# A change to a kernel

A Trainium2 kernel in raw Bass for eight cores. Each change is traced through the code before it is run; then its result is given, and at the end why.

## The inputs

From the reference program:

~~~python
kernel_name = 'mk_macaron_d1_jaxref_1024_40c268'
def setup_inputs(seed: int = 0):
    np.random.seed(seed)
    _w = jnp.asarray
    def _L0_attn_setup():
        import math
        import jax, jax.numpy as jnp
        import numpy as np
        D = 1024
        B, L = (4, 4096)
        def _linear(x, W, b):
            return jnp.einsum('bld,ed->ble', x, W) + b
        def _ma_k_activation(x, k=0.02):
            x = x / math.sqrt(x.shape[-1])
            return jax.nn.sigmoid(x * k)
        def _ma_q_activation(x):
            x = -x / math.sqrt(x.shape[-1])
            return -jnp.where(x >= 0, x, 0.02 * x)
        key = jax.random.key(seed)
        ks = jax.random.split(key, 9)
        s = 1.0 / math.sqrt(D)
        return {'x': jax.random.normal(ks[0], (B, L, D), dtype=jnp.float32), 'Wq1': jax.random.uniform(ks[1], (D, D), jnp.float32, -s, s), 'bq1': jax.random.uniform(ks[2], (D,), jnp.float32, -s, s), 'Wk1': jax.random.uniform(ks[3], (D, D), jnp.float32, -s, s), 'bk1': jax.random.uniform(ks[4], (D,), jnp.float32, -s, s), 'Wk2': jax.random.uniform(ks[5], (D, D), jnp.float32, -s, s), 'bk2': jax.random.uniform(ks[6], (D,), jnp.float32, -s, s), 'Wproj': jax.random.uniform(ks[7], (D, D), jnp.float32, -s, s), 'bproj': jax.random.uniform(ks[8], (D,), jnp.float32, -s, s)}
    _L0_attn_in = _L0_attn_setup()
    def _L0_ffn_setup():
        import jax, jax.numpy as jnp
        import numpy as np
        HIDDEN = 1024
        INNER = 4096
        def _weight_quant(w):
            scale = 1.0 / jnp.clip(jnp.mean(jnp.abs(w)), 1e-05)
            wq = jnp.clip(jnp.round(w * scale), -1.0, 1.0) / scale
            return w + jax.lax.stop_gradient(wq - w)
        def _act_quant(x):
            scale = 127.0 / jnp.clip(jnp.max(jnp.abs(x), axis=-1, keepdims=True), 1e-05)
            xq = jnp.clip(jnp.round(x * scale), -128.0, 127.0) / scale
            return x + jax.lax.stop_gradient(xq - x)
        def _bitlinear(x, w):
            return jnp.einsum('bsi,oi->bso', _act_quant(x), _weight_quant(w))
        key = jax.random.key(seed)
        k0, k1, k2, k3 = jax.random.split(key, 4)
        x = jax.random.normal(k0, (4, 2048, HIDDEN), dtype=jnp.float32)
        w_gate = jax.random.normal(k1, (INNER, HIDDEN), dtype=jnp.float32) / np.sqrt(HIDDEN)
        w_up = jax.random.normal(k2, (INNER, HIDDEN), dtype=jnp.float32) / np.sqrt(HIDDEN)
        w_down = jax.random.normal(k3, (HIDDEN, INNER), dtype=jnp.float32) / np.sqrt(INNER)
        return {'x': x, 'w_gate': w_gate, 'w_up': w_up, 'w_down': w_down}
    _L0_ffn_in = _L0_ffn_setup()
    _d = {
        "L0_attn_x": _L0_attn_in["x"],
        "L0_attn_Wq1": _L0_attn_in["Wq1"],
        "L0_attn_bq1": _L0_attn_in["bq1"],
        "L0_attn_Wk1": _L0_attn_in["Wk1"],
        "L0_attn_bk1": _L0_attn_in["bk1"],
        "L0_attn_Wk2": _L0_attn_in["Wk2"],
        "L0_attn_bk2": _L0_attn_in["bk2"],
        "L0_attn_Wproj": _L0_attn_in["Wproj"],
        "L0_attn_bproj": _L0_attn_in["bproj"],
        "L0_ffn_w_gate": _L0_ffn_in["w_gate"],
        "L0_ffn_w_up": _L0_ffn_in["w_up"],
        "L0_ffn_w_down": _L0_ffn_in["w_down"],
    }
    _x0 = _d["L0_attn_x"]
    _d["L0_attn_x"] = jax.random.normal(jax.random.fold_in(jax.random.key(seed), 1), (8, 4096, 1024), dtype=_x0.dtype)
    del _x0
    return _d
~~~

## The kernel

This version passes the check below. Parts that the changes do not touch are left out, as marked.

~~~python
import numpy as np
from contextlib import ExitStack
import concourse.bass as bass
import concourse.mybir as mybir
from concourse.bass_utils import run_bass_kernel_spmd
F32 = mybir.dt.float32
I32 = mybir.dt.int32
BF16 = mybir.dt.bfloat16
FP8 = mybir.dt.float8e4
AF = mybir.ActivationFunctionType
ALU = mybir.AluOpType
AXX = mybir.AxisListType.X
# ... lines 13 to 17 left out
D = 1024
# ... lines 19 to 22 left out
RING = (28, 36)
KB = 1024
# ... lines 25 to 34 left out
class Queue:
# ... lines 36 to 40 left out
    def wait_ge(self, sig, key):
        v = sig.value(key)
        if self.passed.get(sig, 0) >= v:
            return
        self.passed[sig] = v
        if self.open is not None:
            self.e.wait_ge(*self.open)
        self.open = (sig.h, v)
        if not self.attach:
            self.flush()
# ... lines 51 to 54 left out
    def run(self, ins):
        if self.open is not None:
            ins.wait_op(self.open[0], self.open[1], "sem-ge")
            self.open = None
        return ins
    def then_inc(self, ins, sig, key):
        self.run(ins).then_inc(sig.h, sig.step)
        sig.n += sig.step
        sig.now[key] = sig.n
# ... lines 64 to 148 left out
def emit(nc, st, L, counts):
    NC = L // CT
    NA = L // AT
# ... lines 152 to 163 left out
    bpr = nc.dram_tensor("bpr", [D], F32, kind="ExternalInput")
    x1_hbm = nc.dram_tensor("x1s", [L, D], F32, kind="Internal")
    tern_hbm = [nc.dram_tensor(f"tern{i}", [128, 32768], FP8, kind="Internal") for i in range(3)]
    wdf_hbm = nc.dram_tensor("wdf", [128, 57344], FP8, kind="Internal")
    src_of = [x_hbm, x1_hbm]
    dst_of = [x1_hbm, y_hbm]
    te, ve, se, ge, sy = nc.tensor, nc.vector, nc.scalar, nc.gpsimd, nc.sync
    T, V, S, G, Y = Queue(te, False), Queue(ve, True), Queue(se, True), Queue(ge, False), Queue(sy, False)
    def sig(name, step=1):
        return Signal(st, nc, name, counts, step)
    t_mean, t_dg, t_mx, t_spread, t_qx = sig("t_mean"), sig("t_dg"), sig("t_mx"), sig("t_spread"), sig("t_qx")
    t_gate, t_up, t_down = sig("t_gate"), sig("t_up"), sig("t_down")
    t_turn, t_proj, t_out = sig("t_turn"), sig("t_proj"), sig("t_out")
    v_small, v_bank7, v_gate, v_h, v_max = sig("v_small"), sig("v_bank7"), sig("v_gate"), sig("v_h"), sig("v_max")
    v_tq, v_evac, v_qx, v_tern = sig("v_tq"), sig("v_evac"), sig("v_qx"), sig("v_tern")
    v_kv, v_scank, v_scankv, v_mix, v_scan2 = sig("v_kv"), sig("v_scank"), sig("v_scankv"), sig("v_mix"), sig("v_scan2")
    s_out, v_comb = sig("s_out"), sig("v_comb")
    s_aq, s_sx, g_form, v_fm = sig("s_aq"), sig("s_sx"), sig("g_form"), sig("v_fm")
    t_seven = sig("t_seven")
    d_fm = [sig(f"d_fm{i}", 16) for i in range(3)]
    d_wdf = [sig(f"d_wdf{i}", 16) for i in range(4)]
    d_copy = [sig(f"d_cp{i}", 16) for i in range(3)]
    d_wd = [sig(f"d_wd{i}", 16) for i in range(4)]
    s_abs, s_mag, s_tern, s_xd, s_bank6 = sig("s_abs"), sig("s_mag"), sig("s_tern"), sig("s_xd"), sig("s_bank6")
    s_silu, s_habs, s_round = sig("s_silu"), sig("s_habs"), sig("s_round")
    s_norm, s_vb, s_k, s_q, s_k2, s_rec = (sig("s_norm"), sig("s_vb"), sig("s_k"), sig("s_q"), sig("s_k2"),
                                           sig("s_rec"))
# ... lines 191 to 197 stand in the diff
    d_add = [sig(f"d_add{i}", 16) for i in range(2)]
    d_slot = [sig(f"d_sl{i}", 16) for i in range(16)]
    d_keep = [sig(f"d_keep{i}", 16) for i in range(2)]
    d_w = [sig(f"d_w{i}", 16) for i in range(5)]
    d_xt = [sig(f"d_xt{i}", 16) for i in range(4)]
    d_rw = [sig(f"d_rw{i}", 16) for i in range(8)]
    def at(name, shape, dt, off):
        assert BASE + off + int(np.prod(shape[1:])) * mybir.dt.size(dt) <= 229344, name
        return nc.alloc_sbuf_tensor_at(name, shape, dt, offset=BASE + off)
    O_WG, O_WU, O_WD = 0, 32 * KB, 64 * KB
    WG = at("wg8", [128, 8, INNER], FP8, O_WG)
    WU = at("wu8", [128, 8, INNER], FP8, O_WU)
    WD = at("wd8", [128, 32, D], FP8, O_WD)
    O_H = 96 * KB
    hring = at("hring", [128, RING[0] * 2, CT], F32, O_H)
    hring2 = at("hring2", [128, RING[1] * 2, CT], F32, O_WD + 16 * KB)
    hs = [[h[:, 2 * i:2 * i + 2, :] for i in range(n)] for h, n in zip((hring, hring2), RING)]
    hq = [hring[:, 2 * i, :].bitcast(BF16).rearrange("p (a b) -> p a b", a=2) for i in range(RING[0])]
    hf = [hring2[:, 2 * i:2 * i + 2, :].rearrange("p a b -> p (a b)").bitcast(BF16) for i in range(RING[1])]
    WDF = [at(f"wdf{i}", [128, 4096], FP8, O_WD + i * 4096) for i in range(4)]
    o = O_H + RING[0] * 2048
    O_XR = o
    xr = [at(f"xr{i}", [128, D], F32, o + i * 4096) for i in range(2)]
    o += 8192
# ... lines 222 to 228 left out
    o += 4096
    s2b = [at(f"s2b{i}", [128, CT], F32, o + i * 1024) for i in range(2)]
    o += 2048
    O_KEEP = o
    xp = [at(f"xp{i}", [128, D], F32, o + i * 4096) for i in range(2)]
    o += 8192
    xd = at("xd", [128, D], F32, o)
    o += 4096
    qx = at("qx", [128, D], BF16, o)
    o += 2048
    aq = [at(f"aq{i}", [128, 8, CT], BF16, o + i * 4096) for i in range(2)]
    o += 8192
    O_AQ1 = o - 4096
    cgb = [at(f"cgb{i}", [128, CT], F32, o + i * 1024) for i in range(2)]
    o += 2048
    dg = at("dg", [128, 2, 128], F32, o)
    o += 1024
    ident = at("ident", [128, 128], F32, o)
    o += 512
    identb = at("identb", [128, 128], BF16, o)
    o += 256
    ones = at("ones", [128, 2, 128], F32, o)
    o += 1024
    sm = at("sm", [128, 320], F32, o)
# ... lines 253 to 262 stand in the diff
    c_2eps = sm[:, 1:2]
    c_nmag = sm[:, 2:3]
    wmean = [sm[:, 5 + 4 * m:6 + 4 * m] for m in range(3)]
    rsc = [sm[:, 6 + 4 * m:7 + 4 * m] for m in range(3)]
    cmb = [sm[:, 7 + 4 * m:8 + 4 * m] for m in range(3)]
    asum = [sm[:, 16 + 16 * m:32 + 16 * m] for m in range(3)]
    asr = sm[:, 64:65]
    stt_ = [sm[:, 66 + 12 * t:78 + 12 * t] for t in range(2)]
    mv = sm[:, 90:94].rearrange("p (t k) -> p t k", t=2)
    vep, yy, tt_, negm = sm[:, 94:96], sm[:, 96:98], sm[:, 98:100], sm[:, 100:102]
    cmax, pt1, rp = sm[:, 102:104], sm[:, 104:106], sm[:, 106:108]
    aqs, bqs, cgc = sm[:, 108:110], sm[:, 110:112], sm[:, 112:114]
    cus = [sm[:, 114 + 2 * i:116 + 2 * i] for i in range(2)]
    hm, hc, s2s = sm[:, 118:120], sm[:, 120:122], sm[:, 122:124]
    cdv = [sm[:, 124 + 2 * i:126 + 2 * i] for i in range(2)]
    bsb = sm[:, 128:152]
    kcc, kvc, s2c = sm[:, 152:160], sm[:, 160:168], sm[:, 168:176]
    oac, tqc = sm[:, 176:184], sm[:, 184:192]
    rs_tab = sm[:, 192:224]
    nm_tab = sm[:, 224:256]
    yst = [sm[:, 256 + 12 * t:268 + 12 * t] for t in range(2)]
    ymv = sm[:, 280:284].rearrange("p (t k) -> p t k", t=2)
    yve, yyy, ytt = sm[:, 284:286], sm[:, 286:288], sm[:, 288:290]
    ps = st.enter_context(nc.psum_tensor("ps", [128, 8, 512], F32))
    psb = ps[:, :, :].bitcast(BF16)
    def bank(b):
# ... lines 289 to 297 stand in the diff
    abs_scr = at("absscr", [128, 2048], BF16, O_XR + 8192)
    half = {}
    for k, off in ((15, O_XR), (10, O_H + 2 * 8192), (7, O_WD + 3 * 8192)):
        for i in range(2):
            half[k, i] = at(f"half{k}_{i}", [128, D], F32, off + i * 4096)
    d_half = {h: sig(f"d_hf{h[0]}_{h[1]}", 16) for h in half}
    wg_b = at("wgb", [128, 8, 2 * D], BF16, O_WG)
    wu_b = at("wub", [128, 8, 2 * D], BF16, O_WU)
    wk_t, wk2_t = wg_b[:, :, 0:D], wg_b[:, :, D:2 * D]
    wq_t, wp_t = wu_b[:, :, 0:D], wu_b[:, :, D:2 * D]
    OB = [at(f"ob{i}", [128, 8, AT], BF16, O_WD + i * 8192) for i in range(2)]
    OUT = [at(f"out{i}", [128, D], F32, O_WD + 16 * KB + i * 4096) for i in range(2)]
    OA = [at(f"oa{i}", [128, AT + 1], F32, O_XR + 16416 + i * 2080) for i in range(3)]
    KB_ = [at(f"kb{i}", [128, AT], F32, O_H + i * 2048) for i in range(3)]
    KV = [at(f"kv{i}", [128, AT], F32, O_H + 6144 + i * 2048) for i in range(3)]
    K2 = [at(f"kk{i}", [128, AT], F32, O_H + 12288 + i * 2048) for i in range(3)]
    EB = [at(f"eb{i}", [128, AT], F32, O_H + 18432 + 8224 + i * 2048) for i in range(2)]
    XNT = [at(f"xnt{i}", [128, 8, AT + 1], BF16, a) for i, a in enumerate((O_XR + 8192, O_H + 18432))]
    VBG = [at(f"vb{i}", [128, 4, AT], F32, a)
           for i, a in enumerate([O_H + (32 + 8 * i) * KB for i in range(3)] + [O_WD + 24 * KB])]
    TQ = [at(f"tqa{i}", [128, AT + 1], F32, a) for i, a in enumerate((O_XR, O_AQ1, O_XR + 4096))]
    XT = [at(f"xt{i}", [128, D], F32, O_KEEP + i * 4096) for i in range(4)]
    srcs = [wgt, wut, wdt]
    dsts = [WG, WU, WD]
    up_early = [(12, 4), (13, 5), (14, 6), (15, 7)]
# ... lines 323 to 335 left out
    def piece_src(m, j):
        if m < 2:
            ob, icg = divmod(j, 2)
            return bass.AP(srcs[m], icg * 4 * 128 * INNER + ob * 512,
                           [[INNER, 128], [128 * INNER, 4], [1, 512]])
        return bass.AP(srcs[m], j * 2 * 128 * D, [[D, 128], [128 * D, 2], [1, D]])
# ... lines 342 to 373 left out
                tern_done(q, 2, 5)
                q.wait_ge(v_tern, (2, "tile", 20))
                q.wait_ge(s_tern, (2, "tile", 21))
    FORMS = [(lambda j: j * 1536 + 1024, (0, 0), (1, 1), ALU.add),
             (lambda j: 24576 + j * 1024, (1, 0), (0, 0), ALU.subtract),
             (lambda j: 24576 + j * 1024 + 512, (0, 1), (1, 1), ALU.subtract),
             (lambda j: 40960 + j * 1024, (1, 0), (1, 1), ALU.add),
             (lambda j: 40960 + j * 1024 + 512, (0, 0), (0, 1), ALU.add)]
    def form_at(c, p):
        n = (c - 2) * NP + p
        return n // 2 if n >= 0 and n % 2 == 0 and n // 2 < 5 * NP else None
    def forms_saved(q):
        for i in range(3):
            q.wait_ge(d_fm[i], max(k for k in range(5 * NP) if k % 3 == i))
        for i in range(3):
            q.wait_ge(d_copy[i], 0)
    def down_bank(c, t2):
        return 0 if c == NC - 1 and t2 == 0 else 4
    def first_tq(q, s):
        if s == 1:
            q.wait_ge(t_up, (0, NC - 1, NP - 1))
        else:
            q.wait_ge(d_st[s // 2], (0, NC - 1, s // 2))
            q.wait_ge(v_small, ("ystat", NC - 1, s // 2, 1))
    def sync_program():
# ... lines 399 to 417 stand in the diff
            piece(1, j, k)
        for j, k in up_kept:
            if k >= 8:
                tern_done(Y, 0, k)
            else:
                Y.wait_ge(s_abs, (1, k + 8))
            piece(1, j, k)
        for j in range(16):
            tern_done(Y, 0, j)
        Y.then_inc(sy.dma_start(out=tern_hbm[0].ap(), in_=WG[:, :, :].rearrange("p a b -> p (a b)")), d_keep[0], 0)
        def again(j):
            if j in up_again:
                tern_done(Y, 1, j)
                piece(1, up_again[j], up_slot[j], (1, up_again[j], "again"))
        for j in range(4):
            again(j)
        def down_piece(i):
            j = dn_order[i]
            k = dn_slot[j]
            if i < 8:
                tern_done(Y, 1, {8: 6, 4: 12, 9: 7, 10: 8, 15: 11, 5: 13, 6: 14, 7: 15}[k])
            else:
                Y.wait_ge(s_abs, (2, dn_order[i - 8]))
            piece(2, j, k)
        def down_tile(n, before):
# ... lines 443 to 449 left out
            Y.then_inc(sy.dma_start(out=half[h][:, :], in_=wdt.ap()[n * 128:(n + 1) * 128, :]), d_half[h], n)
        for c in range(NC + 1):
            if c + 1 < NC:
                sync_prep(0, c + 1, only=0)
            for p in range(NP):
# ... lines 455 to 467 left out
                if c == 0:
# ... lines 469 to 474 left out
                    if p == 6:
                        for j in range(16):
                            tern_done(Y, 1, j)
                        Y.then_inc(sy.dma_start(out=tern_hbm[1].ap(), in_=WU[:, :, :].rearrange("p a b -> p (a b)")),
# ... lines 479 to 481 left out
                if c == 1 and p == 12:
                    for j in range(16):
                        tern_done(Y, 2, j)
                    for i in range(2):
                        Y.then_inc(sy.dma_start(out=wdf_hbm.ap()[:, 0:24576].rearrange("p (a b) -> p a b", a=16)
                                                [:, :, 512 * i:512 * i + 512],
                                                in_=WD[:, i:32:2, 512 * i:512 * i + 512]), d_copy[i], 0)
                    Y.then_inc(sy.dma_start(out=tern_hbm[2].ap(), in_=WD[:, :, :].rearrange("p a b -> p (a b)")),
                               d_copy[2], 0)
                if c == NC - 1 and p == 2:
                    for t4 in range(4):
                        sync_xt(0, t4)
                if c == NC and p == 9:
                    for t4 in range(4):
                        sync_xt(1, t4)
                k = form_at(*divmod(c * NP + p - 1, NP))
                if k is not None:
                    Y.wait_ge(v_fm, k)
                    o = FORMS[k % 5][0](k // 5)
                    Y.then_inc(sy.dma_start(out=wdf_hbm.ap()[:, o:o + 512], in_=fm[k % 3][:, :]), d_fm[k % 3], k)
# ... lines 502 to 536 left out
        for t2, hf_ in ((0, 0), (0, 1), (1, 0), (1, 1)):
            r0 = (NC - 1) * CT + t2 * 128
            Y.wait_ge(v_evac, (1, NC - 1, t2, hf_))
            Y.then_inc(sy.dma_start(out=y_hbm.ap()[r0:r0 + 128, hf_ * 512:hf_ * 512 + 512],
# ... lines 541 to 544 left out
    def sync_block(n):
# ... lines 546 to 550 left out
        Y.then_inc(sy.dma_start(out=WDF[n % 4][:, 0:w], in_=wdf_hbm.ap()[:, o:o + w]), d_wdf[n % 4], n)
    def sync_plain(i):
        Y.wait_ge(t_gate, (1, NC - 1, 4 * i + 3))
        Y.then_inc(sy.dma_start(out=WG[:, :, i * D:(i + 1) * D],
                                in_=tern_hbm[2].ap()[:, i * 8 * D:(i + 1) * 8 * D].rearrange("p (a b) -> p a b", a=8)),
                   d_wd[i], 0)
    def sync_prep(f, c, only=None):
        for t2 in range(2):
# ... lines 559 to 565 left out
            Y.then_inc(sy.dma_start(out=xp[t2][:, :], in_=src_of[f].ap()[r0:r0 + 128, :]), d_xp[t2], (f, c))
    def sync_resid(f, c):
        for t2 in range(2):
# ... lines 569 to 583 left out
            Y.then_inc(sy.dma_start(out=xr[t2][:, :], in_=src_of[f].ap()[r0:r0 + 128, :]), d_xr[t2], (f, c))
    def sync_store(f, c, t2):
        r0 = c * CT + t2 * 128
        Y.wait_ge(v_evac, (f, c, t2, 1) if f == 0 else (1, c, ("11", "22")[t2]))
        Y.then_inc(sy.dma_start(out=dst_of[f].ap()[r0:r0 + 128, :], in_=xr[t2][:, :]), d_st[t2], (f, c, t2))
# ... lines 589 to 594 left out
    def sync_xt(c, t4):
        ti = 4 * c + t4
# ... lines 597 to 600 left out
        else:
            Y.wait_ge(t_turn, (c - 1, 2 * t4 + 1))
        Y.wait_ge(d_st[ti % 2], (0, ti // 2, ti % 2))
        Y.then_inc(sy.dma_start(out=XT[t4][:, :], in_=x1_hbm.ap()[ti * 128:(ti + 1) * 128, :]), d_xt[t4], c)
    def sync_tern(m, q, dead):
        Y.wait_ge(*((t_out, (NA - 1, 7)) if dead is None else (t_proj, dead)))
        Y.wait_ge(d_keep[m], 0)
        Y.then_inc(sy.dma_start(out=(WG, WU)[m][:, :, q * D:(q + 1) * D],
# ... lines 609 to 623 left out
    def tensor_program():
# ... lines 625 to 633 left out
        def mean(m):
            T.wait_ge(v_small, ("asr", m))
            bank7(("mean", m))
            T.then_inc(te.matmul(out=ps[:, 7, 0:1], lhsT=ones[:, 0, :], rhs=asr, start=True, stop=True), t_mean, m)
        def spread(sig_, key):
            te.transpose(out=ps[:, 7, 0:128], in_=dg[:, 0, :], identity=ident[:, :])
            T.then_inc(te.transpose(out=ps[:, 7, 128:256], in_=dg[:, 1, :], identity=ident[:, :]), sig_, key)
        def prep(f, c, n):
# ... lines 642 to 645 left out
            if n in (12, 15):
# ... lines 647 to 649 left out
                for ic in range(8):
                    tp = te.transpose(out=psb[:, 6 if c == 0 else 6 + f, ic * 128:(ic + 1) * 128],
                                      in_=qx[:, ic * 128:(ic + 1) * 128], identity=identb[:, :])
                T.then_inc(tp, t_qx, (f, c, t2))
        def gate_up(f, c, p):
# ... lines 655 to 666 left out
            for t2 in range(2):
                i0 = (2 * p + t2) * 128
                for ic in range(8):
                    mm = te.matmul(out=ps[:, k, t2 * CT:(t2 + 1) * CT], lhsT=WG[:, ic, i0:i0 + 128],
# ... lines 671 to 681 left out
            for t2 in range(2):
                i0 = (2 * p + t2) * 128
                for ic in range(8):
                    mm = te.matmul(out=ps[:, 2 + k, t2 * CT:(t2 + 1) * CT], lhsT=WU[:, ic, i0:i0 + 128],
                                   rhs=aq[c % 2][:, ic, :], start=(ic == 0), stop=(ic == 7))
            T.then_inc(mm, t_up, (f, c, p))
        def down(c, t2, pr):
# ... lines 689 to 702 left out
            for i2 in range(2):
                for hf in range(2):
                    mm = te.matmul(out=bank(b + hf), lhsT=hq[sl][:, i2, t2 * 128:(t2 + 1) * 128],
                                   rhs=WD[:, 2 * pr + i2, hf * 512:(hf + 1) * 512],
                                   start=(pr == 0 and i2 == 0), stop=(pr == NP - 1 and i2 == 1))
            T.then_inc(mm, t_down, (0, c, t2, pr))
        def seven(c, b):
# ... lines 710 to 725 left out
            for pr in prs:
                h = hf[ring(1, c, pr)]
# ... lines 728 to 735 left out
                for bk, a, w in terms:
                    mm = te.matmul(out=bank(bk), lhsT=a, rhs=W[:, o + w:o + w + 512],
# ... lines 738 to 740 left out
        def plain(t2, hf_, pr):
# ... lines 742 to 745 left out
            for n in (2 * pr, 2 * pr + 1):
# ... lines 747 to 749 left out
                mm = te.matmul(out=bank(2 * t2 + hf_), lhsT=hf[ring(1, NC - 1, pr)][:, a:a + 128],
                               rhs=WG[:, n % 8, w:w + 512], start=(n == 0), stop=(n == 31))
            T.then_inc(mm, t_down, (1, t2, hf_, pr))
        def ffn(f):
            for c in range(NC + 1):
                for p in range(NP):
# ... lines 756 to 769 left out
                    if p == 0 and c > 0:
                        T.wait_ge(v_max, (f, c - 1, "all"))
                        bank7(("hm", f, c - 1))
                        te.transpose(out=ps[:, 7, 0:128], in_=mx[(c - 1) % 2][:, 0, 0:128], identity=ident[:, :])
                        T.then_inc(te.transpose(out=ps[:, 7, 128:256], in_=mx[(c - 1) % 2][:, 0, 128:256],
# ... lines 775 to 804 left out
        def turn(c, i):
            t4, h = divmod(i, 2)
            T.wait_ge(s_norm, (c, t4))
            bank6(("xnt", c, i))
            for k in range(4):
                tp = te.transpose(out=ps[:, 6, k * 128:(k + 1) * 128],
                                  in_=XT[t4][:, (4 * h + k) * 128:(4 * h + k + 1) * 128], identity=ident[:, :])
            T.then_inc(tp, t_turn, (c, i))
        def project(c, dc, wi):
            s = c * 8 + dc
            b = s % 2
            w, off = ((wk_t, 1), (wq_t, 1), (wk2_t, 0))[wi]
            if s >= 2:
                T.wait_ge((s_k, s_q, s_k2)[wi], s - 2)
            elif wi == 0:
                T.wait_ge(v_evac, (0, NC - 1, 0, s))
            elif wi == 1:
                T.wait_ge(v_h, (0, NC - 1, NP - 2 + s))
            else:
                T.wait_ge(v_evac, (0, NC - 1, 1, s))
            T.wait_ge(d_w[4 if wi == 2 and dc >= 4 else wi], 0)
            T.wait_ge(s_bank6, ("xnt", c, 7))
            if wi == 2:
                T.wait_ge(g_col, c)
            for kc in range(8):
                mm = te.matmul(out=bank(2 * wi + b), lhsT=w[:, kc, dc * 128:(dc + 1) * 128],
                               rhs=XNT[c % 2][:, kc, off:off + AT], start=(kc == 0), stop=(kc == 7))
            T.then_inc(mm, t_proj, (c, dc, wi))
        def out_proj(c, u, b):
            t4, hf = divmod(u, 2)
            if b == 7:
                bank7((c, u), s_out)
            elif u == 1:
                T.wait_ge(s_k2, NA * 8 - 2)
            elif u == 2:
                T.wait_ge(s_k2, NA * 8 - 1)
# ... lines 841 to 853 stand in the diff
        for n in range(16):
            prep(0, 0, n)
        ffn(0)
        units = attn_units()
        for s in range(NA * 8 + 1):
            c, dc = divmod(s, 8)
            if c < NA:
                for wi in range(3):
                    if s >= 2 or wi == 2:
                        project(c, dc, wi)
            if s in units:
                out_proj(*units[s], 7)
            if c + 1 < NA:
                for i in turns(c, dc):
                    turn(c + 1, i)
            if s >= NA * 8 - 8:
                for n in FIRST_PREP["T"][s - NA * 8 + 8]:
                    prep(1, 0, n)
        ffn(1)
    def vector_program():
        def small(ins, key):
            V.then_inc(ins, v_small, key)
        def newton(tag, var, vv, y, tmp, rounds):
            if 0 in rounds:
                small(ve.tensor_scalar(out=vv, in0=var, scalar1=EPS_LN, scalar2=None, op0=ALU.add), (tag, "v"))
                V.wait_ge(v_small, (tag, "v"))
                small(ve.tensor_scalar(out=smi[:, 0:2], in0=vv.bitcast(I32), scalar1=1, scalar2=None,
                                       op0=ALU.logical_shift_right), (tag, "i"))
                V.wait_ge(v_small, (tag, "i"))
                small(ve.tensor_scalar(out=y.bitcast(I32), in0=smi[:, 0:2], scalar1=-1.0, scalar2=float(0x5F3759DF),
                                       op0=ALU.mult, op1=ALU.add), (tag, "y", -1))
            for r in rounds:
                V.wait_ge(v_small, (tag, "y", r - 1))
                small(ve.tensor_tensor(out=tmp, in0=y, in1=y, op=ALU.mult), (tag, "a", r))
                V.wait_ge(v_small, (tag, "a", r))
                small(ve.scalar_tensor_tensor(out=tmp, in0=tmp, scalar=-0.5, in1=vv, op0=ALU.mult, op1=ALU.mult),
                      (tag, "b", r))
                V.wait_ge(v_small, (tag, "b", r))
                small(ve.scalar_tensor_tensor(out=y, in0=tmp, scalar=1.5, in1=y, op0=ALU.add, op1=ALU.mult),
                      (tag, "y", r))
        def mean(m):
            V.wait_ge(s_abs, (m, {0: 15, 1: 5, 2: 5}[m]))
            small(ve.reduce_sum(out=asr, in_=asum[m], axis=AXX), ("asr", m))
# ... lines 897 to 900 left out
            V.run(ve.reciprocal(out=rsc[m], in_=wmean[m]))
            small(ve.tensor_scalar(out=cmb[m], in0=wmean[m], scalar1=1.0 / (254.0 if m == 2 else 127.0),
                                   scalar2=None, op0=ALU.mult), ("cmb", m))
        def tern(m, key, dst, src, view, under):
            V.wait_ge(v_small, ("cmb", m))
            small(ve.tensor_scalar(out=src.bitcast(I32), in0=src, scalar1=rsc[m], scalar2=None, op0=ALU.mult),
# ... lines 907 to 920 left out
        def prep(f, c, n):
            tag = ("x", f, c)
            if n in (1, 2):
                t2 = n - 1
                V.wait_ge(d_xp[t2], (f, c))
                V.run(ve.bn_stats(out=stt_[t2][:, 0:6], in_=xp[t2][:, 0:512]))
                small(ve.bn_stats(out=stt_[t2][:, 6:12], in_=xp[t2][:, 512:1024]), (tag, "st", t2))
            if n == 3:
                for t2 in range(2):
                    V.wait_ge(v_small, (tag, "st", t2))
                    small(ve.bn_aggr(out=mv[:, t2, :], in_=stt_[t2]), (tag, "ag", t2))
                V.wait_ge(v_small, (tag, "ag", 1))
                small(ve.tensor_scalar(out=negm, in0=mv[:, :, 0], scalar1=-1.0, scalar2=None, op0=ALU.mult),
# ... lines 934 to 936 left out
            if n in (7, 9):
                t2 = (n - 7) // 2
                V.wait_ge(s_xd, (f, c, t2, "abs"))
                small(ve.reduce_max(out=cmax[:, t2:t2 + 1], in_=xd[:, :], axis=AXX), (tag, "mx", t2))
            if n == 10:
                V.wait_ge(v_small, (tag, "mx", 1))
                small(ve.tensor_tensor(out=pt1, in0=yy, in1=cmax, op=ALU.mult), (tag, "p0"))
                V.wait_ge(v_small, (tag, "p0"))
                small(ve.tensor_scalar(out=pt1, in0=pt1, scalar1=EPS_Q, scalar2=None, op0=ALU.max), (tag, "p1"))
                V.wait_ge(v_small, (tag, "p1"))
                small(ve.tensor_scalar(out=cgc, in0=pt1, scalar1=cmb[0], scalar2=None, op0=ALU.mult), (tag, "cgc"))
                small(ve.reciprocal(out=rp, in_=pt1), (tag, "rp"))
                small(ve.tensor_scalar(out=cus[c % 2], in0=pt1, scalar1=cmb[1], scalar2=None, op0=ALU.mult),
                      (tag, "cu"))
                V.wait_ge(v_small, (tag, "rp"))
                small(ve.scalar_tensor_tensor(out=aqs, in0=rp, scalar=127.0, in1=yy, op0=ALU.mult, op1=ALU.mult),
                      (tag, "aqs"))
                V.wait_ge(v_small, (tag, "aqs"))
                small(ve.tensor_tensor(out=bqs, in0=aqs, in1=negm, op=ALU.mult), (tag, "bqs"))
# ... lines 956 to 961 left out
                small(ve.tensor_tensor(out=dg[:, :, :], in0=ones[:, :, :],
# ... lines 963 to 968 left out
            if n in (11, 14):
# ... lines 970 to 975 left out
                V.then_inc(ve.tensor_scalar(out=qx[:, :], in0=xd[:, :], scalar1=MAGIC, scalar2=MAGIC,
                                            op0=ALU.add, op1=ALU.subtract), v_qx, (f, c, t2))
# ... lines 978 to 991 left out
        def gate_mul(f, c, p):
# ... lines 993 to 1003 left out
            V.then_inc(ve.tensor_tensor(out=pp[b][:, :, :], in0=two(bank(k)),
                                        in1=cgb[c % 2][:, :].unsqueeze(1).to_broadcast([128, 2, CT]), op=ALU.mult),
                       v_gate, (f, c, p))
        def up_mul(f, c, p):
# ... lines 1008 to 1036 left out
            V.then_inc(ve.tensor_tensor(out=hs[f][sl][:, :, :], in0=two(bank(2 + k)), in1=pp[b][:, :, :], op=ALU.mult),
# ... lines 1038 to 1043 left out
        def s2_scales(f, c):
# ... lines 1045 to 1048 left out
            small(ve.tensor_tensor(out=hm, in0=hm, in1=cus[c % 2], op=ALU.mult), (tag, 0))
            V.wait_ge(v_small, (tag, 0))
            small(ve.tensor_scalar(out=hm, in0=hm, scalar1=EPS_Q, scalar2=None, op0=ALU.max), (tag, 1))
            V.wait_ge(v_small, (tag, 1))
            small(ve.reciprocal(out=hc, in_=hm), (tag, 2))
            V.wait_ge(v_small, (tag, 2))
            small(ve.scalar_tensor_tensor(out=s2s, in0=hc, scalar=127.0, in1=cus[c % 2], op0=ALU.mult, op1=ALU.mult),
# ... lines 1056 to 1058 left out
            small(ve.tensor_tensor(out=dg[:, :, :], in0=ones[:, :, :],
# ... lines 1060 to 1078 left out
        def evac(f, c, t2):
            for hf in range(2):
# ... lines 1081 to 1083 left out
                V.then_inc(ve.scalar_tensor_tensor(out=xr[t2][:, hf * 512:(hf + 1) * 512], in0=bank(down_bank(c, t2) + hf),
                                                   scalar=cdv[c % 2][:, t2:t2 + 1],
                                                   in1=xr[t2][:, hf * 512:(hf + 1) * 512],
                                                   op0=ALU.mult, op1=ALU.add), v_evac, (f, c, t2, hf))
# ... lines 1088 to 1090 left out
        def row_stats(c, t2):
            V.wait_ge(v_evac, (0, c, t2, 1))
            V.run(ve.bn_stats(out=yst[t2][:, 0:6], in_=xr[t2][:, 0:512]))
            small(ve.bn_stats(out=yst[t2][:, 6:12], in_=xr[t2][:, 512:1024]), ("ystat", c, t2, 1))
        def row_factors(c, t2):
            V.wait_ge(v_small, ("ystat", c, t2, 1))
            small(ve.bn_aggr(out=ymv[:, t2, :], in_=yst[t2]), ("yag", c, t2))
            if t2 == 1:
# ... lines 1099 to 1101 left out
                V.run(ve.tensor_copy(out=rs_tab[:, 2 * c:2 * c + 2], in_=yyy))
                small(ve.scalar_tensor_tensor(out=nm_tab[:, 2 * c:2 * c + 2], in0=ymv[:, :, 0], scalar=-1.0,
# ... lines 1104 to 1113 left out
        def comb(f, c):
            V.wait_ge(t_seven, (c, 7))
            V.wait_ge(s_sx, (f, c))
            V.then_inc(ve.tensor_tensor(out=sX[:, :], in0=bank(5), in1=sX[:, :], op=ALU.add), v_comb, (f, c, "u"))
            V.wait_ge(v_comb, (f, c, "u"))
            V.then_inc(ve.tensor_tensor(out=pT[:, :], in0=bank(6), in1=sX[:, :], op=ALU.subtract),
                       v_comb, (f, c, "p"))
        def pre(f, c):
            V.wait_ge(v_small, ("cd", f, c))
            V.wait_ge(v_comb, (f, c, "p"))
            for t2 in range(2):
                V.wait_ge(d_xr[t2], (f, c))
                q = xr[t2][:, t2 * 512:(t2 + 1) * 512]
                V.then_inc(ve.scalar_tensor_tensor(out=q, in0=pT[:, :], scalar=cdv[c % 2][:, t2:t2 + 1], in1=q,
                                                   op0=ALU.mult, op1=ALU.add), v_evac, (f, c, ("p1", "p2")[t2]))
        def quarter(f, c, t2, hf_, key):
            q = xr[t2][:, hf_ * 512:(hf_ + 1) * 512]
            V.then_inc(ve.scalar_tensor_tensor(out=q, in0=bank(4 if hf_ else 5), scalar=cdv[c % 2][:, t2:t2 + 1],
                                               in1=q, op0=ALU.mult, op1=ALU.add), v_evac, (f, c, key))
# ... lines 1133 to 1141 left out
        def ffn(f):
            for c in range(NC + 1):
                for p in range(NP):
# ... lines 1145 to 1164 left out
                    if c > 0 and p == (11 if f == 0 and c == 1 else 4):
                        V.wait_ge(v_bank7, ("s2b", f, c - 1))
                        small(ve.tensor_scalar(out=cdv[(c - 1) % 2], in0=hm, scalar1=cmb[2], scalar2=None,
# ... lines 1168 to 1210 left out
            if f == 1:
                for t2, hf_ in ((0, 0), (0, 1), (1, 0), (1, 1)):
# ... lines 1213 to 1215 left out
                    V.then_inc(ve.scalar_tensor_tensor(out=q, in0=bank(2 * t2 + hf_),
                                                       scalar=cdv[(NC - 1) % 2][:, t2:t2 + 1], in1=q,
                                                       op0=ALU.mult, op1=ALU.add), v_evac, (1, NC - 1, t2, hf_))
        def sums(s, part):
# ... lines 1220 to 1231 left out
            if part == 1:
                if c > 0:
                    V.wait_ge(g_kcc, s - 8)
                V.then_inc(ve.tensor_tensor_scan(out=KB_[r][:, :], data0=KB_[r][:, :], data1=KB_[r][:, :],
                                                 initial=kcc[:, dc:dc + 1], op0=ALU.add, op1=ALU.bypass), v_scank, s)
            if part == 2:
# ... lines 1238 to 1240 left out
                V.then_inc(ve.tensor_tensor_scan(out=KV[r][:, :], data0=KV[r][:, :], data1=KV[r][:, :],
                                                 initial=kvc[:, dc:dc + 1], op0=ALU.add, op1=ALU.bypass), v_scankv, s)
        def mix(s, part):
# ... lines 1244 to 1251 left out
            if part == 1:
# ... lines 1253 to 1257 left out
                V.then_inc(ve.scalar_tensor_tensor(out=OA[r][:, 1:AT + 1], in0=TQ[r][:, 1:AT + 1], scalar=1.0,
                                                   in1=KV[r][:, :], op0=ALU.add, op1=ALU.mult), v_mix, (s, "oa"))
            if part == 2:
# ... lines 1261 to 1264 left out
                V.then_inc(ve.tensor_tensor(out=EB[e][:, :], in0=VB(s), in1=OA[r][:, 0:AT], op=ALU.subtract),
# ... lines 1266 to 1269 left out
            if part == 3:
                V.wait_ge(v_mix, (s, "e"))
                V.wait_ge(s_k2, s)
                V.then_inc(ve.scalar_tensor_tensor(out=K2[r][:, :], in0=K2[r][:, :], scalar=1.0, in1=EB[e][:, :],
                                                   op0=ALU.add, op1=ALU.mult), v_mix, (s, "k2"))
            if part == 4:
                V.wait_ge(v_mix, (s, "k2"))
                if c > 0:
                    V.wait_ge(g_s2c, s - 8)
                V.then_inc(ve.tensor_tensor_scan(out=K2[r][:, :], data0=K2[r][:, :], data1=K2[r][:, :],
                                                 initial=s2c[:, dc:dc + 1], op0=ALU.add, op1=ALU.bypass), v_scan2, s)
            if part == 5:
                V.wait_ge(v_scan2, s)
                V.wait_ge(g_tq0, s)
                V.then_inc(ve.scalar_tensor_tensor(out=EB[e][:, :], in0=TQ[r][:, 0:AT], scalar=1.0, in1=K2[r][:, :],
                                                   op0=ALU.add, op1=ALU.mult), v_mix, (s, "q2"))
            if part == 6:
                V.wait_ge(v_mix, (s, "q2"))
                if c >= 2:
                    V.wait_ge(t_out, (c - 2, 7))
                elif c == 0:
                    forms_saved(V)
                V.then_inc(ve.scalar_tensor_tensor(out=OB[c % 2][:, dc, :], in0=EB[e][:, :], scalar=K2SCALE / 4.0,
                                                   in1=OA[r][:, 1:AT + 1], op0=ALU.mult, op1=ALU.add),
                           v_mix, (s, "ob"))
        V.wait_ge(g_iota, 1)
# ... lines 1296 to 1302 stand in the diff
        small(ve.memset(tqc, -1.0), "const")
        V.wait_ge(d_b, 2)
# ... lines 1305 to 1320 stand in the diff
        for j in gate_order:
            piece(0, j, j)
        mean(1)
        for n in range(8, 16):
            prep(0, 0, n)
        for j in range(4):
            piece(1, j, up_slot[j])
        ffn(0)
        for s in range(NA * 8 + 1):
            c, dc = divmod(s, 8)
            live = c < NA
            if s > 0:
                mix(s - 1, 0)
            if live:
                sums(s, 0)
            if s > 0:
                mix(s - 1, 1)
            if live:
                sums(s, 1)
            if s == 1:
                evac(0, NC - 1, 1)
            if s > 0:
                mix(s - 1, 2)
            if s == 1:
                row_stats(NC - 1, 1)
# ... lines 1346 to 1359 left out
    def scalar_program():
        scratch = []
        def abs_piece(m, j, k, out):
            S.wait_ge(d_slot[k], (m, j))
            S.wait_ge(v_small, "const")
# ... lines 1365 to 1414 left out
        def ffn(f):
            for c in range(NC + 1):
                for p in range(NP):
# ... lines 1418 to 1432 left out
                    if f == 1 and step["comb"] is not None:
                        S.wait_ge(t_seven, (step["comb"], 7))
                        S.then_inc(se.copy(out=sX[:, :], in_=bank(4)), s_sx, (f, step["comb"]))
# ... lines 1436 to 1439 left out
                    for j in step["quant"]:
                        S.wait_ge(v_tq, (f, c - 1, j))
                        q = ring(f, c - 1, j)
                        S.then_inc(se.copy(out=hq[q][:, :, :] if f == 0 else two(hf[q][:, 0:512]), in_=tq[j % 2][:, :, :]),
# ... lines 1444 to 1469 left out
        def norm(c, t4):
            ti = 4 * c + t4
            S.wait_ge(d_xt[t4], c)
            S.wait_ge(v_small, ("tab", ti // 2))
            S.then_inc(se.activation(out=XT[t4][:, :], in_=XT[t4][:, :], func=AF.Identity,
                                     scale=rs_tab[:, ti:ti + 1], bias=nm_tab[:, ti:ti + 1]), s_norm, (c, t4))
        def turn(c, i):
            t4, h = divmod(i, 2)
# ... lines 1478 to 1487 left out
            quarter = bank(6).rearrange("p (a b) -> p a b", a=4)
            S.then_inc(se.copy(out=VBG[g][:, :, t4 * 128:(t4 + 1) * 128], in_=quarter), s_vb, (c, i))
# ... lines 1490 to 1497 left out
            S.then_inc(se.copy(out=XNT[c % 2][:, 4 * h:4 * h + 4, 1 + t4 * 128:129 + t4 * 128], in_=quarter),
                       s_bank6, ("xnt", c, i))
        def evac_k(s):
# ... lines 1501 to 1508 left out
            S.then_inc(se.activation(out=KB_[r][:, :], in_=bank(b), func=AF.Exp, bias=bsb[:, 8 + dc:9 + dc]), s_k, s)
        def evac_q(s):
# ... lines 1511 to 1518 left out
            S.then_inc(se.activation(out=TQ[r][:, 1:AT + 1], in_=bank(2 + b), func=AF.Tanh, scale=0.5,
                                     bias=bsb[:, dc:dc + 1]), s_q, s)
        def evac_k2(s):
# ... lines 1522 to 1528 left out
            S.then_inc(se.activation(out=K2[r][:, :], in_=bank(4 + b), func=AF.Tanh, scale=0.5 * K2SCALE,
                                     bias=bsb[:, 16 + dc:17 + dc]), s_k2, s)
        def out_copy(c, u, b):
            t4, hf_ = divmod(u, 2)
            ti = 4 * c + t4
            S.wait_ge(t_out, (c, u))
            if ti >= 2:
                S.wait_ge(d_add[ti % 2], ti - 2)
            else:
                forms_saved(S)
            S.then_inc(se.copy(out=OUT[ti % 2][:, hf_ * 512:(hf_ + 1) * 512], in_=bank(b)), s_out, (c, u))
# ... lines 1540 to 1593 left out
    def gpsimd_program():
        def w_load(i, c0, c1, done):
            w, src = ((wk_t, wk1t), (wq_t, wq1t), (wk2_t, wk2t), (wp_t, wpt))[i]
            G.then_inc(ge.dma_start(out=w[:, :, c0:c1], in_=bass.AP(src, c0, [[D, 128], [128 * D, 8], [1, c1 - c0]])),
                       d_w[done], 0)
        def col(c):
            if c == 0:
                G.wait_ge(t_mx, (0, NC - 1))
                G.then_inc(ge.memset(XNT[0][:, :, 0:1], 0.0), g_col, 0)
            else:
# ... lines 1604 to 1608 left out
                G.then_inc(ge.tensor_copy(out=XNT[c % 2][:, :, 0:1], in_=XNT[(c - 1) % 2][:, :, AT:AT + 1]), g_col, c)
        G.run(ge.iota(iop[:, :], [[0, 128]], channel_multiplier=1, allow_small_or_imprecise_dtypes=True))
        G.then_inc(ge.iota(iof[:, :], [[1, 128]], channel_multiplier=0, allow_small_or_imprecise_dtypes=True),
                   g_iota, 1)
        def form(c, j):
            h = hf[ring(1, c, j)]
            G.wait_ge(s_round, (1, c, j))
            G.then_inc(ge.tensor_tensor(out=h[:, 512:768], in0=h[:, 0:256], in1=h[:, 256:512], op=ALU.add),
                       g_form, (c, j, "sums"))
            G.run(ge.tensor_tensor(out=h[:, 768:896], in0=h[:, 0:128], in1=h[:, 384:512], op=ALU.add))
            G.wait_ge(g_form, (c, j, "sums"))
            ends = h[:, 0:512].rearrange("p (a b) -> p a b", a=4)[:, 0:4:3, :]
            G.then_inc(ge.tensor_tensor(out=two(h[:, 128:384]), in0=two(h[:, 128:384]), in1=ends, op=ALU.subtract),
                       g_form, (c, j))
        G.wait_ge(d_keep[0], 0)
        G.wait_ge(d_keep[1], 0)
        G.wait_ge(t_gate, (0, NC - 1, 7))
        w_load(0, 0, D, 0)
        G.wait_ge(t_up, (0, NC - 1, 7))
        w_load(1, 0, D, 1)
        G.wait_ge(t_gate, (0, NC - 1, 11))
        w_load(2, 0, D // 2, 2)
        G.wait_ge(t_gate, (0, NC - 1, NP - 1))
        w_load(2, D // 2, D, 4)
        G.wait_ge(t_up, (0, NC - 1, NP - 1))
        w_load(3, 0, D, 3)
        def add_out(c, u):
            t4, hf_ = divmod(u, 2)
# ... lines 1637 to 1644 stand in the diff
            c, dc = divmod(s, 8)
            r = s % 3
            if c < NA:
                if s >= 3:
                    G.wait_ge(v_mix, (s - 3, "q2"))
                else:
                    first_tq(G, s)
                if c > 0:
                    G.wait_ge(g_tqc, s - 8)
                G.then_inc(ge.tensor_copy(out=TQ[r][:, 0:1], in_=tqc[:, dc:dc + 1]), g_tq0, s)
                G.wait_ge(s_q, s)
                G.wait_ge(g_tq0, s)
                G.then_inc(ge.tensor_copy(out=tqc[:, dc:dc + 1], in_=TQ[r][:, AT:AT + 1]), g_tqc, s)
            if s > 0:
                q = s - 1
                qd, qr = q % 8, q % 3
                if q >= 3:
                    G.wait_ge(v_mix, (q - 3, "ob"))
                else:
                    G.wait_ge(s_round, (0, NC - 1, NP - 1))
                    G.wait_ge(v_tq, (0, NC - 1, NP - 1))
                if q >= 8:
                    G.wait_ge(g_oac, q - 8)
                G.then_inc(ge.tensor_copy(out=OA[qr][:, 0:1], in_=oac[:, qd:qd + 1]), g_oa0, q)
                G.wait_ge(v_mix, (q, "oa"))
                G.wait_ge(g_oa0, q)
                G.then_inc(ge.tensor_copy(out=oac[:, qd:qd + 1], in_=OA[qr][:, AT:AT + 1]), g_oac, q)
            if c < NA:
                G.wait_ge(v_scank, s)
                G.then_inc(ge.tensor_copy(out=kcc[:, dc:dc + 1], in_=KB_[r][:, AT - 1:AT]), g_kcc, s)
                G.wait_ge(v_scankv, s)
                G.then_inc(ge.tensor_copy(out=kvc[:, dc:dc + 1], in_=KV[r][:, AT - 1:AT]), g_kvc, s)
            if s > 0:
                q = s - 1
                G.wait_ge(v_scan2, q)
# ... lines 1680 to 1685 stand in the diff
            add_out(NA - 1, u)
        for c in range(1, NC):
            for p in range(NP):
                for j in plans[1][c, p]["quant"]:
                    form(c - 1, j)
    sync_program()
    tensor_program()
    vector_program()
    scalar_program()
    gpsimd_program()
def build_nc(L=4096):
    counts = {}
    for _ in range(2):
        nc = bass.Bass("TRN2", target_bir_lowering=False)
        with ExitStack() as st:
            emit(nc, st, L, counts)
    return nc
def kernel(**inp):
    def f32c(a):
        return np.ascontiguousarray(np.asarray(a, dtype=np.float32))
    x = f32c(inp["L0_attn_x"])
    B, L, _ = x.shape
    wT = {
        "wq1t": f32c(np.asarray(inp["L0_attn_Wq1"]).T),
        "wk1t": f32c(np.asarray(inp["L0_attn_Wk1"]).T),
# ... lines 1711 to 1718 left out
        "bpr": f32c(inp["L0_attn_bproj"]),
# ... lines 1720 to 1725 left out
~~~

## The check

Each version is built for the chip and then run in the instruction-level simulator with its race detector on. The run must end, and the outputs must be finite and agree with the reference within bounds. A version can fail by a data race, a semaphore race, a deadlock, NaN or inf, wrong values, a read of memory that it has not written, or a refusal by the build. The simulator fills memory that was never written with NaN and refuses most reads of bytes that still belong to an earlier tile.

## Change 1, to the kernel above

~~~diff
--- before.py
+++ after.py
@@ -191,7 +191,8 @@
     g_iota, g_col, g_tq0, g_tqc, g_kcc, g_kvc = (sig("g_iota"), sig("g_col"), sig("g_tq0"), sig("g_tqc"),
                                                  sig("g_kcc"), sig("g_kvc"))
     g_oa0, g_oac, g_s2c = sig("g_oa0"), sig("g_oac"), sig("g_s2c")
-    d_b, d_bp = sig("d_b", 16), sig("d_bp", 16)
+    d_b = sig("d_b", 16)
+    d_bias = [sig(f"d_bias{i}", 16) for i in range(4)]
     d_xp = [sig(f"d_xp{i}", 16) for i in range(2)]
     d_xr = [sig(f"d_xr{i}", 16) for i in range(2)]
     d_st = [sig(f"d_st{i}", 16) for i in range(2)]
@@ -253,10 +254,6 @@
     o += 1280
     smi = at("smi", [128, 8], I32, o)
     o += 32
-    bp3 = at("bp3", [3, D], BF16, o)
-    o += 2048
-    on3 = at("on3", [3, 128], BF16, o)
-    o += 256
     fm = [at(f"fm{i}", [128, 512], FP8, o + i * 512) for i in range(3)]
     o += 1536
     assert BASE + o <= 229344, o
@@ -289,9 +286,6 @@
         return ps[:, b, :]
     iop = at("iop", [128, 128], F32, O_XR)
     iof = at("iof", [128, 128], F32, O_XR + 512)
-    brow = at("brow", [1, D], F32, O_XR + 1024)
-    brem = at("brem", [1, D], F32, O_XR + 1024 + 4096)
-    bh = [at(f"bh{i}", [1, D], BF16, O_H + i * 2048) for i in range(3)]
     slot_off = ([O_WU + i * 8192 for i in range(4)] + [O_WD + i * 8192 for i in range(4)]
                 + [O_H + i * 8192 for i in range(7)] + [O_XR])
     slots = [at(f"stg{i}", [128, 2048], F32, a) for i, a in enumerate(slot_off)]
@@ -399,19 +393,12 @@
         for i, b in enumerate((bq1, bk1, bk2)):
             Y.then_inc(sy.dma_start(out=bsb[:, 8 * i:8 * i + 8], in_=b.ap().rearrange("(j p) -> p j", p=128),
                                     allow_slow_non_contiguous=True), d_b, i)
-        Y.then_inc(sy.dma_start(out=brow[:, :], in_=bpr.ap()[None, :]), d_bp, "row")
-        Y.wait_ge(v_small, "bh")
-        for i in range(3):
-            Y.then_inc(sy.dma_start(out=bp3[i:i + 1, :], in_=bh[i][:, :]), d_bp, i)
         sync_prep(0, 0)
         def piece(m, j, k, key=None):
             Y.then_inc(sy.dma_start(out=shaped(slots[k][:, :], m), in_=piece_src(m, j)), d_slot[k], key or (m, j))
         for j in range(16):
-            if j == 8:
-                Y.wait_ge(d_bp, 2)
             if j == 15:
                 Y.wait_ge(v_small, "iofree")
-                Y.wait_ge(v_small, "bh")
             piece(0, j, j)
         for j, k in up_early:
             tern_done(Y, 0, k)
@@ -841,13 +828,10 @@
             else:
                 T.wait_ge(s_out, (c, u - 3))
             T.wait_ge(d_w[3], 0)
-            T.wait_ge(d_bp, 2)
-            T.wait_ge(v_small, "const")
             T.wait_ge(v_mix, (c * 8 + 7, "ob"))
-            te.matmul(out=bank(b), lhsT=on3[:, :], rhs=bp3[:, hf * 512:(hf + 1) * 512], start=True, stop=False)
             for kc in range(8):
                 mm = te.matmul(out=bank(b), lhsT=OB[c % 2][:, kc, t4 * 128:(t4 + 1) * 128],
-                               rhs=wp_t[:, kc, hf * 512:(hf + 1) * 512], start=False, stop=(kc == 7))
+                               rhs=wp_t[:, kc, hf * 512:(hf + 1) * 512], start=(kc == 0), stop=(kc == 7))
             T.then_inc(mm, t_out, (c, u))
         mean(0)
         mean(1)
@@ -1296,7 +1280,6 @@
         V.run(ve.tensor_tensor(out=ident[:, :], in0=iop[:, :], in1=iof[:, :], op=ALU.is_equal))
         small(ve.tensor_tensor(out=identb[:, :], in0=iop[:, :], in1=iof[:, :], op=ALU.is_equal), "iofree")
         V.run(ve.memset(ones[:, :, :], 1.0))
-        V.run(ve.memset(on3[:, :], 1.0))
         V.run(ve.memset(c_2eps, 2 * EPS_KC))
         V.run(ve.memset(c_nmag, -MAGIC))
         V.run(ve.memset(sm[:, 152:184], 0.0))
@@ -1305,16 +1288,6 @@
         V.run(ve.tensor_scalar(out=bsb[:, 0:8], in0=bsb[:, 0:8], scalar1=0.5, scalar2=None, op0=ALU.mult))
         small(ve.tensor_scalar(out=bsb[:, 16:24], in0=bsb[:, 16:24], scalar1=0.5 * K2SCALE, scalar2=None,
                                op0=ALU.mult), "bias")
-        V.wait_ge(d_bp, "row")
-        small(ve.tensor_copy(out=bh[0][:, :], in_=brow[:, :]), "bh0")
-        V.wait_ge(v_small, "bh0")
-        small(ve.tensor_tensor(out=brem[:, :], in0=brow[:, :], in1=bh[0][:, :], op=ALU.subtract), "brem")
-        V.wait_ge(v_small, "brem")
-        small(ve.tensor_copy(out=bh[1][:, :], in_=brem[:, :]), "bh1")
-        V.wait_ge(v_small, "bh1")
-        small(ve.tensor_tensor(out=brow[:, :], in0=brem[:, :], in1=bh[1][:, :], op=ALU.subtract), "brow")
-        V.wait_ge(v_small, "brow")
-        small(ve.tensor_copy(out=bh[2][:, :], in_=brow[:, :]), "bh")
         for n in range(1, 8):
             prep(0, 0, n)
         mean(0)
@@ -1637,8 +1610,14 @@
             ti = 4 * c + t4
             if hf_ == 1:
                 G.wait_ge(s_out, (c, u))
+                G.wait_ge(d_bias[t4], c)
                 G.then_inc(ge.dma_start(out=x1_hbm.ap()[ti * 128:(ti + 1) * 128, :], in_=OUT[ti % 2][:, :],
                                         accum_op=ALU.add), d_add[ti % 2], ti)
+        def add_bias(c, t4):
+            ti = 4 * c + t4
+            G.wait_ge(d_xt[t4], c)
+            G.then_inc(ge.dma_start(out=x1_hbm.ap()[ti * 128:(ti + 1) * 128, :], in_=bass.AP(bpr, 0, [[0, 128], [1, D]]),
+                                    accum_op=ALU.add), d_bias[t4], c)
         col(0)
         units = attn_units()
         for s in range(NA * 8 + 1):
@@ -1680,6 +1659,8 @@
                 G.then_inc(ge.tensor_copy(out=s2c[:, q % 8:q % 8 + 1], in_=K2[q % 3][:, AT - 1:AT]), g_s2c, q)
             if s in units:
                 add_out(*units[s])
+            if c < NA and dc % 2 == 0:
+                add_bias(c, dc // 2)
             if c + 1 < NA and dc == 3:
                 col(c + 1)
         for u in range(8):
~~~

### Trace

1. The diff, hunk by hunk.
   - Signals: `d_bp` goes; `d_bias` becomes four DMA signals of step 16.
   - SBUF: `bp3` (2048 B) and `on3` (256 B) go; `fm` moves down by 2304 B. `brow`, `brem` and `bh` go from O_XR and O_H.
   - Sync: the bias loads go, with `Y.wait_ge(v_small, "bh")` twice and `Y.wait_ge(d_bp, 2)` before piece 8.
   - Tensor, `out_proj`: waits on `d_bp` and "const" go, the `on3`×`bp3` matmul goes, and the start flag moves to `kc == 0`.
   - Vector: `on3` memset and the bf16 three-way split go.
   - GpSimd: `add_out` gains `G.wait_ge(d_bias[t4], c)`; `add_bias` accumulates a broadcast `bpr` into 128 rows of `x1_hbm`; the loop calls it for even `dc`.

2. SBUF layout. Nothing grows. `fm` is placed from the running `o`, and `assert BASE + o <= 229344` still follows it. `fm` stays within the space formerly ending the layout. Closed.

3. Do the removed staging waits protect anything else? Slot 15 lies at O_XR, where `iop` and `iof` sit. `Y.wait_ge(v_small, "iofree")` remains before piece 15, and "iofree" is signalled by the `identb` instruction. The preceding `ident` instruction reads the same inputs on the in-order Vector queue, and its count comes first. Slots 8 to 14 lie at O_H, where only `bh` lived at that time; with `bh` gone, the `d_bp` wait guarded nothing else.

4. Does Tensor lose a needed order with "const"? In `out_proj` that wait covered `on3`, which is no longer read. The remaining operands are `OB`, covered by `v_mix (c*8+7, "ob")`, and `wp_t`, covered by `d_w[3]`. "const" itself is still signalled by the `tqc` memset.

5. Accumulation in the output bank. For `kc` = 0 start is true and for `kc` = 7 stop is true; eight matmuls form one group writing `[128, 512]` in one bank. The Trainium skill's PSUM page says that the first matmul of a group must clear the written bits, and that happens. The result lacks the bias, which must now arrive through HBM.

6. The new DMA's shape. The source is `[[0, 128], [1, D]]`, the destination 128 rows by 1024, both fp32. The destination names each element once, and the source may repeat. Accumulate is issued from GpSimd, the engine that has it. Each row range gets the bias once: `c` = 0..7 and `dc` = 0, 2, 4, 6 give `t4` = 0..3, hence `ti` = 0..31 (with L = 4096 and blocks of four 128-row tiles, NA = 8).

7. Can the bias land before XT reads those rows, or before x1 is stored? `G.wait_ge(d_xt[t4], c)` waits for the completed load, which itself waited on `d_st[ti % 2]`. So the store, the load and then the accumulate are ordered.

8. Can that wait hang GpSimd? At s = 8c the XT tiles of block `c` must have been loaded before their transposes, which run in the preceding block through `turn(c + 1, i)`. `sync_xt` for `c` waits on `t_turn (c-1, ...)`, which is earlier still. The needed events do not depend on GpSimd's step s. No cycle appears in the printed lines.

9. Does `add_out` order the second accumulate on the same rows? It waits `d_bias[t4], c`, which is the value 16(c+1), because each `d_bias[t4]` receives one increment of 16 per block. The skill's DMA page warns that two accumulates on the same bytes need a semaphore wait between them, so this wait must really mean that DMA `c` has landed. Question: can another increment on the same semaphore be outstanding at that time?

10. Trace `t4` = 0. `add_bias(0, 0)` is issued at s = 0 and takes `d_bias[0]` to 16. `add_bias(1, 0)` is issued at s = 8 and takes it to 32. The consumer is `add_out(0, 1)`, the first unit with `t4` = 0 and `hf_` = 1. The body of `attn_units` is left out, but bounds follow from printed lines. `out_proj` for block 0 waits `v_mix (7, "ob")`, and Vector runs `mix(7, ·)` in step s = 8, with `sums(8, 0)` and `sums(8, 1)` before its later parts. These need `project` at s = 8, which Tensor issues before any unit of that step. A unit of block 0 at s = 7 would block Tensor before that projection. Units therefore start no earlier than s = 8, one per step, since `units[s]` is unpacked into one call. With units in order, `u` = 1 arrives at s = 9 or later.

11. So at s = 8 GpSimd issues `add_bias(1, 0)` with no earlier wait on `d_bias[0]`. Does some other wait prove `add_bias(0, 0)` complete by then? The only printed wait on `d_bias` is in `add_out`, and `add_bias` waits only on `d_xt`. `d_xt[0], 1` is a load by Sync of other rows, ordered after `t_turn (0, 1)`; it says nothing of the bias DMA. So two DMAs on one semaphore can be in flight.

12. Values: the wait at `add_out(0, 1)` is `d_bias[0] >= 16`. The skill's DMA page explains that each DMA's 16 comes as separate engine completions and that two in flight on one semaphore can fill a count before the first has landed; being on one queue gives no completion order. With 15 from the first and 1 from the second, the wait passes early. That is a wait which different increments can meet.

13. A middle trip, `c` = 3, `t4` = 2: `add_bias(3, 2)` is at s = 28, `add_bias(4, 2)` at s = 36; `add_out(3, 5)` comes at s = 37 at the earliest. Here too the issue of `add_bias(4, 2)` precedes the wait for block 3. The last block, `c` = 7, has no successor, so its final waits cover all increments.

14. Contrast with `d_add`: `out_copy` waits `d_add[ti % 2], ti - 2` before filling OUT, and `add_out` for `ti` waits on `s_out`, so its increments are serialized. `d_xt` is likewise serialized through `s_norm` and `t_turn`. `d_bias[0]` has no such chain before `add_bias(1, 0)`.

15. Weighing. Layout, PSUM flags, removed waits and the XT read close. The fault is the reuse of `d_bias[t4]` by block c+1 before anyone has waited for block c; it is structural on every schedule, since the issue precedes the wait in GpSimd's own program. The actual early pass is unlikely in time, so values may agree, but a detector of unordered increments should report it. A data race on the `x1_hbm` rows would be its consequence, ranked second. The forecast is a semaphore race on `d_bias`, with the remaining doubt resting on how same-queue DMAs are treated.

Verdict before the run: it fails with a semaphore race (chance of passing: 22 in 100).

### Result

The version failed with a semaphore race.

~~~text
SemaphoreRace: Pool (I-36987) waits for semaphore $170 d_bias0 >= 16, which can be met by Pool (I-36825) (incremented it to 16) and also by Pool (I-36953) (incremented it to 32): on hardware the wait may pass after either.
~~~

## Trying a fix

Steps 10 to 12 found it: likely I-36825 is `add_bias(0, 0)`, which takes `d_bias0` to 16, I-36953 is `add_bias(1, 0)`, to 32, and I-36987 is the wait in `add_out(0, 1)`. Each later `add_bias` must first wait for its predecessor on that signal.

~~~diff
--- before.py
+++ after.py
@@ -1617,4 +1617,6 @@
             ti = 4 * c + t4
             G.wait_ge(d_xt[t4], c)
+            if c > 0:
+                G.wait_ge(d_bias[t4], c - 1)
             G.then_inc(ge.dma_start(out=x1_hbm.ap()[ti * 128:(ti + 1) * 128, :], in_=bass.AP(bpr, 0, [[0, 128], [1, D]]),
                                     accum_op=ALU.add), d_bias[t4], c)
~~~

On each of the four signals, increment c is now issued only after all 16 of increment c - 1 have arrived, so no count can be met by a mixture. The wait depends only on a DMA already issued eight steps earlier, so it adds no cycle, and it takes no space. The queue may drop the repeated wait in `add_out`, harmlessly. The remaining risk is a second fault in left-out lines that touch `x1_hbm`. Chance of passing: 88 in 100.

The patched version passed the check.

The run confirms that waiting for block `c - 1` in `add_bias` removes the report; the patched version was not run on a chip. It cures the fault, giving up overlap between bias DMAs of consecutive blocks with the same `t4`. The added wait is not the only cure: separate signals per block parity would likely also answer this report, though the body of `attn_units`, which places the units, is left out. The instructions that the try called likely are settled by the printed lines: only `add_bias` increments `d_bias[0]`, and before the patch only `add_out(0, 1)` waits for it to reach 16.

## Why change 1 failed

The deciding rule is the Trainium skill's DMA page: engines finish independently, each adding to the count, and only the full increment of a DMA means that its data has landed. Before the change the bias entered in the PSUM group, so no bias DMA touched `x1_hbm`. On a chip, an early pass could let the `OUT` accumulate overlap the bias accumulate, and additions could be lost; a loss was not run.

The trace in hindsight. The forecast was right, and steps 10 to 12 decided it. One clause of step 3 is false: the `ident` instruction is issued with `V.run`, which increments nothing, so it has no count that comes first; only the `identb` instruction behind it signals "iofree". The change leaves those lines as they were, so the forecast does not rest on it. Step 8 found no hang only within printed lines; the patched version, with the same bias placement, ends in the simulator. The result also settles step 15's doubt for this wait: the increments of these two Pool DMAs on one queue are not treated as ordered. A data race on the `x1_hbm` rows, ranked second there, would share this cause; neither run reported one.

To carry over. When several DMAs signal one semaphore and a wait asks for less than their total, check that each increment the wait does not count is ordered after that wait, or after the increments that it counts. If it is ordered after neither, the wait can be met by the wrong one.
